# A change to a kernel

A Trainium2 kernel in raw Bass. Each change is traced through the code before it is run; then its result is given, and at the end why.

## The inputs

From the reference program:

~~~python
kernel_name = 'mk_adaln_ffn_d1_seqx_r2_6d2b80'
~~~

The reference program's inputs, by name, type and shape:

~~~text
x: float32 [4, 1024, 1024]
cond_2048: float32 [4, 1024]
L0_cond_W_ih: float32 [1024, 3072]
L0_cond_W_hh: float32 [1024, 3072]
L0_cond_b_ih: float32 [3072]
L0_cond_b_hh: float32 [3072]
L0_ffn_ln_gamma: float32 [1024]
L0_ffn_ln_beta: float32 [1024]
L0_ffn_spline_bases: float32 [64, 16, 16]
L0_ffn_spline_slopes: float32 [64, 16, 16]
L0_ffn_output_scale: float32 [64]
~~~

## The kernel

This version passes the check below. Parts that the changes do not touch are left out, as marked.

~~~python
import concourse.bass as bass
from concourse import mybir
from contextlib import ExitStack
F32 = mybir.dt.float32
F16 = mybir.dt.float16
BF16 = mybir.dt.bfloat16
I32 = mybir.dt.int32
ALU = mybir.AluOpType
ACT = mybir.ActivationFunctionType
AX = mybir.AxisListType
BATCH, SEQ, D = 4, 1024, 1024
P = 128
KB = D // P
CHUNKS = 16
LEN = SEQ // CHUNKS
TOKENS = BATCH * SEQ
SETS = 2
COLS = CHUNKS // SETS * BATCH
QUARTERS = P // COLS
QF = D // QUARTERS
JB = QF // COLS
QW = 3 * QF
RZ = 2 * QF
RECORD = QW + QF
POS = SETS * COLS
WARM_HEADS = 24
WARM_FULL = 20
WARM = WARM_HEADS + WARM_FULL
TILES = LEN // 2
W_SCALE, S_SCALE = 1024.0, 256.0
UNSCALE = 1.0 / (W_SCALE * S_SCALE)
# ... lines 32 to 37 left out
ENDS_TILES = ((0, EARLY), (EARLY, TILES - 2), (TILES - 2, TILES))
ENDS_STEPS = 15
ENDS_MOST = max(b - a for a, b in ENDS_TILES)
NT = 64
SLICE = D // NT
# ... lines 43 to 48 left out
NBLK = 8
BW = TOKENS // NBLK
TB = BW // P
CW = 512
CBLOCKS = 3 * D // CW
KX = 2
XPARTS = KB // KX
# ... lines 56 to 63 stand in the diff
        return ctx.enter_context(nc.semaphore(name))
# ... lines 65 to 74 stand in the diff
    slope_sign = sb("slope_sign", [NT, SLICE])
    acc = [ctx.enter_context(nc.psum_tensor(f"acc{i}", [P, CW], F32)) for i in range(BANKS)]
    sign_b = sb("sign_b", [P, D])
    w_loaded = [sem(f"w_loaded{i}") for i in range(2)]
    x_loaded = [sem(f"x_loaded{i}") for i in range(XPARTS)]
    x_hi_ready, x_lo_ready = sem("x_hi_ready"), sem("x_lo_ready")
    w_hi_ready, w_lo_ready = sem("w_hi_ready"), sem("w_lo_ready")
    acc_ready, acc_free = sem("acc_ready"), sem("acc_free")
    gi_stored = [sem(f"gi_stored{i}") for i in range(TB)]
    bias_loaded, bias_ready = sem("bias_loaded"), sem("bias_ready")
    slopes_loaded, slopes_summed, sign_ready = sem("slopes_loaded"), sem("slopes_summed"), sem("sign_ready")
# ... lines 86 to 91 stand in the diff
    with nc.Block() as block:
        @block.sync
        def _(sp):
            def load_w(j, src, m):
                if j >= 2:
                    sp.wait_ge(w_hi_ready, j - 1)
# ... lines 98 to 104 stand in the diff
                             x_rows[bass.ds(i, count)].rearrange("i q p f -> (i q p) f")).then_inc(rows_begun, 16)
            for j in range(2):
                load_w(j, W_ih, j)
                load_x(0, j * KX)
# ... lines 109 to 112 left out
            sp.dma_start(bias_row[:].rearrange("p q f -> p (q f)"), b_ih.broadcast_to([P, 3 * D])).then_inc(bias_loaded, 16)
            for q in range(QUARTERS):
                sp.dma_start(bias_h[:, q], b_hh[:, q * QW:q * QW + RZ].broadcast_to([P, RZ])).then_inc(bias_loaded, 16)
            for m in range(4, PIECES):
                load_w(m, W_ih, m)
            for q in range(QUARTERS):
                sp.dma_start(t["bias_hn"][q * COLS:(q + 1) * COLS, :],
                             b_hh[:, q * QW + RZ:(q + 1) * QW].broadcast_to([COLS, QF])).then_inc(rows_loaded, 16)
            sp.dma_start(slope_rows[:].rearrange("t j g -> t (j g)"), slopes[:]).then_inc(slopes_loaded, 16)
            sp.dma_start(t["gamma_s"][:], gamma.broadcast_to([P, D])).then_inc(rows_loaded, 16)
            sp.dma_start(t["beta_s"][:], beta.broadcast_to([P, D])).then_inc(rows_loaded, 16)
# ... lines 124 to 126 left out
            sp.wait_ge(x_hi_ready, XPARTS)
            sp.wait_ge(x_lo_ready, XPARTS)
            sp.sem_inc(wait_carrier, 1)
            for k in range(0, KB, KX):
                load_x(1, k)
            sp.wait_ge(sign_ready, 1)
            sp.dma_start(sign_dram[:], slope_sign[:]).then_inc(sign_stored, 16)
            sp.wait_ge(sign_stored, 16)
# ... lines 135 to 141 stand in the diff
                sp.sem_inc(wait_carrier, 1)
# ... lines 143 to 148 stand in the diff
            sp.wait_ge(rows_begun, (NBLK - 1) * 16)
        def split_w_hi(act, j, m):
            act.wait_ge(w_loaded[j % 2], 16 * (j // 2 + 1))
# ... lines 152 to 162 stand in the diff
                split_w_hi(act, m, m)
                split_x_hi(act, 0, 0, m * KX)
            for e in range(ACCS):
                if e + XPARTS < PIECES:
                    split_w_hi(act, e + XPARTS, e + XPARTS)
                if e == 19:
                    act.wait_ge(slopes_summed, 1)
                    nc.scalar.activation(slope_sign[:], slope_sum[:], ACT.Sign).then_inc(sign_ready, 1)
# ... lines 171 to 201 stand in the diff
            if not (first and cb == 0):
                dve.wait_ge(gi_stored[tb], n * (16 * CBLOCKS) + 16 * cb)
            nc.vector.scalar_tensor_tensor(out=out_stage[:, tb], in0=acc[e % BANKS][:], scalar=UNSCALE,
                                           in1=bias_row[:].rearrange("p q f -> p (q f)")[:, cb * CW:(cb + 1) * CW],
                                           op0=ALU.mult, op1=ALU.add).then_inc(acc_free, 1)
        @block.vector
        def _(dve):
# ... lines 209 to 213 left out
            nc.vector.tensor_tensor(bias_row[:, :, 0:RZ], bias_row[:, :, 0:RZ], bias_h[:], ALU.add).then_inc(bias_ready, 1)
            dve.wait_ge(bias_ready, 1)
            for e in range(ACCS):
                if e + XPARTS < PIECES:
                    split_w_lo(dve, e + XPARTS, e + XPARTS)
                if e == 18:
                    dve.wait_ge(slopes_loaded, 16)
                    nc.vector.tensor_reduce(slope_sum[:], slope_rows[:], AX.X, ALU.add).then_inc(slopes_summed, 1)
                if e >= 20:
                    split_x_lo(dve, 1, 1, (e - 20) * KX)
                evict(dve, 0, e, True)
# ... lines 225 to 239 stand in the diff
                nc.vector.memset(t["h"][:, s, 1], 0.0)
                nc.vector.memset(t["hi"][:, s], 0.0)
            nc.vector.memset(t["flag"][:], 1)
        @block.tensor
        def _(pe):
# ... lines 245 to 251 stand in the diff
                    last = nc.tensor.matmul(acc[e % BANKS][:], hi, wl, start=False, stop=k == KB - 1)
                return last
            def whole(n, u, e):
                pe.wait_ge(acc_free, n * ACCS + (e + 1))
                products(u, e, range(KB)).then_inc(acc_ready, 1)
            for e in range(TB):
                pe.wait_ge(acc_free, e + 1)
            for kp in range(XPARTS):
                pe.wait_ge(w_lo_ready, kp + 1)
                pe.wait_ge(x_lo_ready, kp + 1)
                for e in range(TB):
                    last = products(0, e, range(kp * KX, (kp + 1) * KX))
                    if kp == XPARTS - 1:
                        last.then_inc(acc_ready, 1)
            for e in range(TB, ACCS):
# ... lines 267 to 280 stand in the diff
    step(engine.tensor_copy(parts[0], src))
    step(engine.tensor_tensor(left[0], src, parts[0], ALU.subtract))
# ... lines 283 to 289 stand in the diff
        return ctx.enter_context(nc.psum_tensor(name, shape, dt))
    def sem(name):
        return ctx.enter_context(nc.semaphore(name))
    def set_sems(name):
        return [sem(f"{name}_{'ab'[s]}") for s in range(SETS)]
# ... lines 295 to 305 stand in the diff
    rz = sb("rz", [P, SETS, RZ])
    not_z = sb("not_z", [P, SETS, QF])
    rn = sb("rn", [P, SETS, QF])
    n_sum = sb("n_sum", [P, SETS, QF])
# ... lines 310 to 317 stand in the diff
    gap_beyond = sb("gap_beyond", [P, 1])
# ... lines 319 to 356 stand in the diff
        set_sems(n) for n in ("rz_sum_ready", "hn_ready", "rn_ready", "n_sum_ready", "z_old_ready", "new_n_ready", "h_ready", "turned"))
    rz_ready, not_z_ready, n_ready, hi_ready, lo_ready = (
        set_sems(n) for n in ("rz_ready", "not_z_ready", "n_ready", "hi_ready", "lo_ready"))
    saved_hi_ready, saved_lo_ready = set_sems("saved_hi_ready"), set_sems("saved_lo_ready")
    sums_stored, gi_kept, state_out_ready, state_stored, diff_seen = (
        set_sems(n) for n in ("sums_stored", "gi_kept", "state_out_ready", "state_stored", "diff_seen"))
    curves_loaded, split_step = sem("curves_loaded"), sem("split_step")
    h0_loaded, start_shifted, start_step, gap_step, gap_ready, gap_summed, pass_judged, first_judged = (
        sem(n) for n in ("h0_loaded", "start_shifted", "start_step", "gap_step", "gap_ready", "gap_summed",
                         "pass_judged", "first_judged"))
    y_begun, y_added, h_tok_loaded, sum_ready, mean_ready, square_ready, var_ready, rstd_ready, shift_ready = (
        sem(n) for n in ("y_begun", "y_added", "h_tok_loaded", "sum_ready", "mean_ready", "square_ready", "var_ready",
                         "rstd_ready", "shift_ready"))
    xhat_ready, scaled_ready, signed_ready, signs_ready, hit_ready, tile_id_ready, hit_turned, hit_t_ready, affine_ready = (
# ... lines 371 to 376 stand in the diff
    FULL, HEADS, KEPT, DIFFS, LAST = range(5)
    def pair_of(p, i):
        return p * TILES + i + WARM // 2
# ... lines 380 to 385 left out
    def whole(rows, tile):
        return rows[one(tile)].rearrange("o q p f -> (o q p) f")
# ... lines 388 to 399 left out
    with nc.Block() as block:
        def pe_products(s, w, state, first, closing):
            for bank, a, b in ((rz_bank[s], 0, RZ), (n_bank[s], RZ, QW)):
                for j in range(JB):
                    for q in range(QUARTERS):
                        last = nc.tensor.matmul(bank[q * COLS:(q + 1) * COLS, 0:b - a], state[:, s, j], w[:, j, q * QW + a:q * QW + b],
# ... lines 406 to 408 left out
        def pe_step(pe, it, u, seeds, mode=FULL):
            for s in range(SETS):
# ... lines 411 to 428 left out
                else:
                    pe_products(s, w_hi, hi, mode == HEADS, True)
                yield s
        def pe_run(pe, it, u, seeds, mode=FULL, after=(None, None)):
# ... lines 433 to 438 stand in the diff
            nc.tensor.transpose(hit_bank[0:NT, 0:P], hit[:], t["ident"][:]).then_inc(hit_turned, 1)
        def pe_affine(pe, p, batch):
# ... lines 441 to 443 left out
            for i in range(a, b):
                for part in range(3):
                    last = nc.tensor.matmul(affine[:, i], hits_t[:, i], t["affine_parts"][:, part], start=part == 0, stop=part == 2)
            last.then_inc(affine_ready, 1)
# ... lines 448 to 456 stand in the diff
            def one_pass(p, first):
                seeds = p + 2
                with pe.Fori(0, 2) as i:
# ... lines 460 to 466 left out
                if first:
                    pe.wait_ge(rows_split, 5)
# ... lines 469 to 484 left out
        def act_step(act, it, u, s, turns, mode=FULL, after_gates=None, after_tanh=None):
            n = steps_to(it, u)
            if mode == DIFFS:
                act.wait_ge(rz_done[s], n)
                nc.scalar.activation(rz[:, s], rz_bank[s][:], ACT.Sigmoid, scale=UNSCALE).then_inc(rz_ready[s], 1)
                nc.scalar.activation(not_z[:, s], rz_bank[s][:, QF:RZ], ACT.Sigmoid, scale=-UNSCALE).then_inc(not_z_ready[s], 1)
            else:
                act.wait_ge(rz_sum_ready[s], n)
                nc.scalar.activation(rz[:, s], sums[:, s, 0:RZ], ACT.Sigmoid).then_inc(rz_ready[s], 1)
                nc.scalar.activation(not_z[:, s], sums[:, s, QF:RZ], ACT.Sigmoid, scale=-1.0).then_inc(not_z_ready[s], 1)
            if after_gates:
                after_gates()
            act.wait_ge(n_sum_ready[s], n)
            nc.scalar.activation(n_act[:, s], n_sum[:, s], ACT.Tanh).then_inc(n_ready[s], 1)
            if after_tanh:
                after_tanh()
            if mode not in (DIFFS, LAST):
                act.wait_ge(turned[s], n + turns)
                nc.scalar.activation(hi[:, s], h_turned[:, s], ACT.Copy, scale=S_SCALE).then_inc(hi_ready[s], 1)
# ... lines 504 to 518 left out
        def act_squares(act, T):
# ... lines 520 to 522 left out
            nc.scalar.activation(xhat[:], h_tok[:], ACT.Square, bias=neg_mean[:], accum_out=square_sum[:]).then_inc(square_ready, 1)
# ... lines 524 to 527 left out
        def act_signs(act, T):
            act.wait_ge(signed_ready, T)
            nc.scalar.activation(signs[:], signed[:], ACT.Sign).then_inc(signs_ready, 1)
        def act_hit(act, T, tile):
            act.wait_ge(hit_turned, T + 1)
            nc.scalar.activation(hits_t[:, one(tile)].rearrange("t o p -> t (o p)"), hit_bank[0:NT, 0:P], ACT.Copy)\
              .then_inc(hit_t_ready, 1)
        @block.scalar
# ... lines 536 to 545 stand in the diff
                for u in range(2):
                    for s in range(SETS):
                        act_step(act, it, u, s, 0, after_tanh=lambda: act_save(act, it, u, s))
# ... lines 549 to 554 stand in the diff
                for u in range(2):
                    for s in range(SETS):
                        act_step(act, pair_of(p, 0), u, s, turns)
# ... lines 558 to 583 left out
                act_normalise(act, T, TILES - 1)
                act_hit(act, T - 1, TILES - 2)
# ... lines 586 to 592 stand in the diff
                dve.wait_ge(n_done[s], n)
                dve.wait_ge(rz_ready[s], n)
                nc.vector.scalar_tensor_tensor(out=rn[:, s], in0=n_bank[s][:, 0:QF], scalar=UNSCALE, in1=rz[:, s, 0:QF],
                                               op0=ALU.mult, op1=ALU.mult).then_inc(rn_ready[s], 1)
            else:
                dve.wait_ge(rz_done[s], n)
                dve.wait_ge(gi_loaded[s][u], it * 64 + 64)
                nc.vector.scalar_tensor_tensor(out=sums[:, s, 0:RZ], in0=rz_bank[s][:], scalar=UNSCALE, in1=gi[:, s, u, 0:RZ],
                                               op0=ALU.mult, op1=ALU.add).then_inc(rz_sum_ready[s], 1)
# ... lines 602 to 607 stand in the diff
            dve.wait_ge(rn_ready[s], n)
            if mode == DIFFS:
                dve.wait_ge(gi_loaded[s][u], it * 64 + 64)
# ... lines 611 to 616 stand in the diff
            dve.wait_ge(z_old_ready[s], n)
            dve.wait_ge(new_n_ready[s], n)
            if mode not in (HEADS, KEPT):
                dve.wait_ge(h_stored[s][u], it * 16 + (16 - pair_of(0, 0) * 16))
            nc.vector.tensor_tensor(h_new, new_n[:, s], z_old[:, s], ALU.add).then_inc(h_ready[s], 1)
            dve.wait_ge(h_ready[s], n)
            if mode == KEPT:
                dve.wait_ge(state_out_ready[s], it * 2 + (u + 1 - WARM_HEADS))
            nc.vector.transpose(flat(h_turned[:, s]), h_new).then_inc(turned[s], 1)
            if mode in (DIFFS, LAST):
                dve.wait_ge(turned[s], n + (seeds - 1))
# ... lines 628 to 670 left out
        def dve_ends(dve, p, batch, part):
# ... lines 672 to 705 left out
            else:
                step(13, nc.vector.tensor_tensor(hit_ends, hit_ends, miss[:, 0:n], ALU.subtract))
                step(14, nc.vector.tensor_reduce(batch_ends[:, 1], by_expert, AX.X, ALU.max))
                step(15, nc.vector.tensor_tensor(t["ends"][:, 1], batch_ends[:, 1], t["ends"][:, 1] if batch else batch_ends[:, 1], ALU.max))
        @block.vector
        def _(dve):
# ... lines 712 to 721 stand in the diff
            with dve.Fori(WARM_HEADS // 2, WARM // 2) as it:
                for u in range(2):
# ... lines 724 to 729 stand in the diff
                    dve.wait_ge(lo_ready[s], last + (p + 1))
                    if first:
# ... lines 732 to 734 left out
                if first:
                    nc.vector.tensor_copy(next_start[:, 1], h[:, 0, 1]).then_inc(start_step, 1)
                    dve.wait_ge(start_step, 1)
                    dve.wait_ge(start_shifted, 64)
                for s in range(SETS):
                    nc.vector.tensor_copy(h_start[:, s], next_start[:, s])
                    nc.vector.tensor_copy(h[:, s, 1], next_start[:, s])
                    nc.vector.transpose(flat(h_turned[:, s]), next_start[:, s]).then_inc(turned[s], 1)
# ... lines 743 to 745 left out
            def one_pass(p, first):
                seeds = p + 2
# ... lines 748 to 777 left out
                last = steps_to(pair_of(p, TILES - 1), 1)
# ... lines 779 to 847 left out
        def _(pool):
# ... lines 849 to 864 left out
            def one_pass(p, first):
# ... lines 866 to 874 left out
                with pool.Fori(2, TILES + 1) as i:
                    tile(i, True)
# ... lines 877 to 887 stand in the diff
                sp.sem_inc(wait_carrier, 1)
            sp.wait_ge(n_sum_ready[s], steps_to(it, u))
            sp.sem_inc(wait_carrier, 1)
        def store_sums(sp, it, s, u):
            record = sums_dram[bass.ds(it * 2 + (u - WARM_HEADS), 1), s].rearrange("o p f -> p (o f)")
            sp.wait_ge(gi_loaded[s][u], it * 64 + 64)
            sp.sem_inc(wait_carrier, 1)
# ... lines 895 to 901 stand in the diff
            sp.dma_start(states_dram[bass.ds(it * 2 + (u + 1 - WARM_HEADS), 1), s].rearrange("o p f -> p (o f)"), state_out[:, s])\
              .then_inc(state_stored[s], 16)
        def load_sums(sp, pos, s, u):
            sp.dma_start(gi[:, s, u], sums_dram[bass.ds(pos - DIFF_FROM, 1), s].rearrange("o p f -> p (o f)"))\
              .then_inc(gi_loaded[s][u], 64)
# ... lines 907 to 909 left out
        def store_h(sp, it, tile, s, u):
            sp.wait_ge(h_ready[s], steps_to(it, u))
            sp.sem_inc(wait_carrier, 1)
            at = (u * SETS + s) * COLS
# ... lines 914 to 932 left out
        def begin_y(sp, tile):
            sp.dma_start(whole(y_rows, tile), whole(x_rows, tile)).then_inc(y_begun, 16)
        @block.sync
        def _(sp):
            for s in range(SETS):
                sp.sem_inc(sums_stored[s], 16)
                sp.sem_inc(state_stored[s], 16)
# ... lines 940 to 953 stand in the diff
                for u in range(2):
                    for s in range(SETS):
                        store_sums(sp, it, s, u)
                        gi_used(sp, it, s, u, True)
# ... lines 958 to 963 stand in the diff
                            store_sums(sp, WARM // 2 - 1, s, u)
                        gi_used(sp, pair_of(p, -1), s, u, first)
                        load_gi(sp, u, s, u)
# ... lines 967 to 971 left out
                if first:
                    for s in range(SETS):
                        sp.wait_ge(sums_stored[s], (WARM_FULL + 1) * 16)
# ... lines 975 to 994 left out
                def rows(i, load):
                    def after(s, u):
# ... lines 997 to 1013 left out
def spline(nc, ctx, t, y_slices):
    def sb(name, shape, dt=F32):
        return ctx.enter_context(nc.sbuf_tensor(name, shape, dt))
    def sem(name):
        return ctx.enter_context(nc.semaphore(name))
    rows, hits_t, curve_parts, row_i, records = t["rows"], t["hits_t"], t["curve_parts"], t["row_i"], t["records"]
# ... lines 1020 to 1040 left out
    GROUPS, at = [], 0
    while at < TILES:
        GROUPS.append((at, min(at + (3 if len(GROUPS) % 2 else 4), TILES)))
        at = GROUPS[-1][1]
# ... lines 1045 to 1048 left out
    ends_turned, row_step, rows_split, tok_ready, tok_known, curve_ready, curve_used = (
        sem(n) for n in ("ends_turned", "row_step", "rows_split2", "tok_ready", "tok_known", "curve_ready", "curve_used"))
    math_step, delta_ready, added = (sem(n) for n in ("math_step", "delta_ready", "added"))
    def curves_of(g):
        a, b = GROUPS[g]
        first = 4 * (g % 2)
        return curve_bank[:, first:first + b - a].rearrange("p i (j c g) -> p (i j) c g", c=2, g=GRID)
    with nc.Block() as block:
# ... lines 1057 to 1084 left out
        def _(dve):
# ... lines 1086 to 1097 left out
            def cells(n):
                a, b = CELLS[n]
                s = slice(a, b)
                scale, tile_id, low, high = (per_tok[:, s, f] for f in range(4))
# ... lines 1102 to 1171 left out
def program(nc, xT, x_rows, h0, W_ih, W_hh, b_ih, b_hh, gamma, beta, gamma_t, beta_t, slopes, tables, out_scale, y):
    gi_dram = nc.dram_tensor("gi_scratch", [TOKENS, 3 * D], F32, kind="Internal").ap()
# ... lines 1174 to 1179 stand in the diff
            "w_hi": ([P, KB, 3 * D], F16), "w_lo": ([P, KB, 3 * D], F16),
            "h": ([P, SETS, 2, QF], F32), "hi": ([P, SETS, JB, COLS], F16),
            "flag": ([1, 1], I32), "bias_hn": ([P, QF], F32),
            "gamma_s": ([P, D], F32), "beta_s": ([P, D], F32),
# ... lines 1184 to 1209 stand in the diff
           L0_ffn_spline_bases, L0_ffn_spline_slopes, L0_ffn_output_scale):
    import numpy as np
# ... lines 1212 to 1243 left out
~~~

## The check

Each version is built for the chip and then run in the instruction-level simulator with its race detector on. The run must end, and the outputs must be finite and agree with the reference within bounds. A version can fail by a data race, a semaphore race, a deadlock, NaN or inf, wrong values, a read of memory that it has not written, or a refusal by the build. The simulator fills memory that was never written with NaN and refuses most reads of bytes that still belong to an earlier tile.

## Change 1, to the kernel above

~~~diff
--- before.py
+++ after.py
@@ -56,8 +56,11 @@
 PIECES = CBLOCKS * XPARTS
 ACCS = CBLOCKS * TB
 BANKS = 8
+EARLY_BLOCKS = NBLK - 1
+RING = 4
+LATE_STEPS = KB // SETS
 def input_product(nc, ctx, t, W_ih, W_hh, b_ih, b_hh, xT, gi_dram, slopes, gamma, beta, gamma_t, beta_t,
-                  out_scale, sign_dram, x_rows, hs_dram):
+                  out_scale, sign_dram, x_rows, hs_dram, late_w):
     def sb(name, shape, dt=F32):
         return ctx.enter_context(nc.sbuf_tensor(name, shape, dt))
     def sem(name):
@@ -65,10 +68,10 @@
     w_hi, w_lo = t["w_hi"], t["w_lo"]
     wstage = sb("wstage", [P, 2, KX, CW])
     xstage = sb("xstage", [P, KB, BW])
-    x_hi = sb("x_hi", [P, 2, KB, BW], F16)
-    x_lo = sb("x_lo", [P, 2, KB, BW], F16)
+    x_even = sb("x_even", [P, 2, KB, BW], F16)
+    x_hi, x_lo = ([x_even[:, part], t["x_keep"][:, part]] for part in range(2))
     out_stage = sb("out_stage", [P, TB, CW])
-    bias_row = sb("bias_row", [P, QUARTERS, QW])
+    bias_row = t["bias_row"]
     bias_h = sb("bias_h", [P, QUARTERS, RZ])
     slope_rows = sb("slope_rows", [NT, SLICE, GRID])
     slope_sum = sb("slope_sum", [NT, SLICE])
@@ -86,6 +89,7 @@
     wait_carrier = sem("wait_carrier")
     rows_begun = sem("rows_begun")
     sign_stored, rows_loaded, rows_ready = sem("sign_stored"), sem("rows_loaded"), sem("rows_ready")
+    late_w_stored = sem("late_w_stored")
     def w_piece(w, m):
         cb, kp = divmod(m, XPARTS)
         return w[:, kp * KX:(kp + 1) * KX, cb * CW:(cb + 1) * CW]
@@ -98,7 +102,8 @@
                     sp.wait_ge(w_lo_ready, j - 1)
                 sp.dma_start(wstage[:, j % 2], w_piece(src.rearrange("(k p) n -> p k n", p=P), m)).then_inc(w_loaded[j % 2], 16)
             def load_x(n, k):
-                sp.dma_start(xstage[:, k:k + KX], xT.rearrange("(k p) n -> p k n", p=P)[:, k:k + KX, bass.ds(n * BW, BW)])\
+                at = 0 if isinstance(n, int) and n == EARLY_BLOCKS else n * BW + BW
+                sp.dma_start(xstage[:, k:k + KX], xT.rearrange("(k p) n -> p k n", p=P)[:, k:k + KX, bass.ds(at, BW)])\
                   .then_inc(x_loaded[k // KX], 16)
             def begin_rows(i, count):
                 sp.dma_start(hs_dram[bass.ds(i, count)].rearrange("i q p f -> (i q p) f"),
@@ -135,7 +140,13 @@
             sp.dma_start(sign_b[:], sign_dram.rearrange("t j -> (t j)").rearrange("(a n) -> a n", a=1).broadcast_to([P, D]))\
               .then_inc(rows_loaded, 16)
             begin_rows(0, 2)
-            with sp.Fori(1, NBLK - 1) as n:
+            sp.wait_ge(w_hi_ready, PIECES)
+            sp.wait_ge(w_lo_ready, PIECES)
+            for k in range(KB):
+                for part, w in enumerate((w_hi, w_lo)):
+                    sp.dma_start(late_w[k, :, :, part],
+                                 w[:, k].rearrange("p (c f) -> p c f", f=CW)).then_inc(late_w_stored, 16)
+            with sp.Fori(1, EARLY_BLOCKS - 1) as n:
                 sp.wait_ge(x_hi_ready, n * XPARTS + XPARTS)
                 sp.sem_inc(wait_carrier, 1)
                 sp.wait_ge(x_lo_ready, n * XPARTS + XPARTS)
@@ -143,6 +154,11 @@
                 for k in range(0, KB, KX):
                     load_x(n + 1, k)
                 begin_rows(n * 5 - 3, 5)
+            sp.wait_ge(x_hi_ready, EARLY_BLOCKS * XPARTS)
+            sp.wait_ge(x_lo_ready, EARLY_BLOCKS * XPARTS)
+            for k in range(0, KB, KX):
+                load_x(EARLY_BLOCKS, k)
+            begin_rows(27, 5)
             for m in range(PIECES):
                 load_w(PIECES + m, W_hh, m)
             sp.wait_ge(rows_loaded, 10 * 16)
@@ -152,11 +168,11 @@
             nc.scalar.activation(w_piece(w_hi, m), wstage[:, j % 2], ACT.Copy, scale=W_SCALE).then_inc(w_hi_ready, 1)
         def split_x_hi(act, n, buf, k):
             act.wait_ge(x_loaded[k // KX], n * 16 + 16)
-            nc.scalar.activation(x_hi[:, buf, k:k + KX], xstage[:, k:k + KX], ACT.Copy, scale=S_SCALE).then_inc(x_hi_ready, 1)
+            nc.scalar.activation(x_hi[buf][:, k:k + KX], xstage[:, k:k + KX], ACT.Copy, scale=S_SCALE).then_inc(x_hi_ready, 1)
         def store_gi(act, n, e):
             cb, tb = divmod(e, TB)
             act.wait_ge(acc_free, n * ACCS + (BANKS + e + 1))
-            act.dma_start(gi_dram[bass.ds(n * BW + tb * P, P), cb * CW:(cb + 1) * CW], out_stage[:, tb]).then_inc(gi_stored[tb], 16)
+            act.dma_start(gi_dram[bass.ds(n * BW + (BW + tb * P), P), cb * CW:(cb + 1) * CW], out_stage[:, tb]).then_inc(gi_stored[tb], 16)
         @block.scalar
         def _(act):
             for m in range(XPARTS):
@@ -171,31 +187,38 @@
                     for k in range(0, KB, KX):
                         split_x_hi(act, 1, 1, k)
                 store_gi(act, 0, e)
-            with act.Fori(1, NBLK - 1, 2) as n:
+            def act_block(n, buf):
+                for e in range(ACCS):
+                    if e == 8:
+                        act.wait_ge(acc_ready, n * ACCS)
+                        act.sem_inc(wait_carrier, 1)
+                        for k in range(0, KB, KX):
+                            split_x_hi(act, n + 1, buf, k)
+                    store_gi(act, n, e)
+            with act.Fori(1, EARLY_BLOCKS - 2, 2) as n:
                 for u in range(2):
-                    for e in range(ACCS):
-                        if e == 8:
-                            act.wait_ge(acc_ready, (n + u) * ACCS)
-                            act.sem_inc(wait_carrier, 1)
-                            for k in range(0, KB, KX):
-                                split_x_hi(act, n + u + 1, u, k)
-                        store_gi(act, n + u, e)
+                    act_block(n + u, u)
+            act_block(EARLY_BLOCKS - 2, 0)
+            act.wait_ge(acc_ready, (EARLY_BLOCKS - 1) * ACCS)
+            for k in range(0, KB, KX):
+                split_x_hi(act, EARLY_BLOCKS, 1, k)
+            act.wait_ge(late_w_stored, 16 * 2 * KB)
             for cb in range(CBLOCKS):
                 for tb in range(TB):
-                    store_gi(act, NBLK - 1, cb * TB + tb)
-                act.wait_ge(acc_ready, (NBLK - 1) * ACCS + (cb + 1) * TB)
+                    store_gi(act, EARLY_BLOCKS - 1, cb * TB + tb)
+                act.wait_ge(acc_ready, (EARLY_BLOCKS - 1) * ACCS + (cb + 1) * TB)
                 for kp in range(XPARTS):
                     split_w_hi(act, PIECES + cb * XPARTS + kp, cb * XPARTS + kp)
             for b in range(TB):
-                act.wait_ge(gi_stored[b], 16 * NBLK * CBLOCKS)
+                act.wait_ge(gi_stored[b], 16 * EARLY_BLOCKS * CBLOCKS)
         def split_w_lo(dve, j, m):
             dve.wait_ge(w_hi_ready, j + 1)
             nc.vector.scalar_tensor_tensor(out=w_piece(w_lo, m), in0=wstage[:, j % 2], scalar=W_SCALE,
                                            in1=w_piece(w_hi, m), op0=ALU.mult, op1=ALU.subtract).then_inc(w_lo_ready, 1)
         def split_x_lo(dve, n, buf, k):
             dve.wait_ge(x_hi_ready, n * XPARTS + (k // KX + 1))
-            nc.vector.scalar_tensor_tensor(out=x_lo[:, buf, k:k + KX], in0=xstage[:, k:k + KX], scalar=S_SCALE,
-                                           in1=x_hi[:, buf, k:k + KX], op0=ALU.mult, op1=ALU.subtract).then_inc(x_lo_ready, 1)
+            nc.vector.scalar_tensor_tensor(out=x_lo[buf][:, k:k + KX], in0=xstage[:, k:k + KX], scalar=S_SCALE,
+                                           in1=x_hi[buf][:, k:k + KX], op0=ALU.mult, op1=ALU.subtract).then_inc(x_lo_ready, 1)
         def evict(dve, n, e, first):
             cb, tb = divmod(e, TB)
             dve.wait_ge(acc_ready, n * ACCS + (e + 1))
@@ -225,15 +248,20 @@
             dve.wait_ge(rows_loaded, 10 * 16)
             nc.vector.tensor_tensor(t["gamma_s"][:], t["gamma_s"][:], sign_b[:], ALU.mult)
             nc.vector.tensor_tensor(t["beta_s"][:], t["beta_s"][:], sign_b[:], ALU.mult).then_inc(rows_ready, 1)
-            with dve.Fori(1, NBLK - 1, 2) as n:
+            def dve_block(n, buf):
+                for e in range(ACCS):
+                    if 12 <= e < 12 + XPARTS:
+                        split_x_lo(dve, n + 1, buf, (e - 12) * KX)
+                    evict(dve, n, e, False)
+            with dve.Fori(1, EARLY_BLOCKS - 2, 2) as n:
                 for u in range(2):
-                    for e in range(ACCS):
-                        if 12 <= e < 12 + XPARTS:
-                            split_x_lo(dve, n + u + 1, u, (e - 12) * KX)
-                        evict(dve, n + u, e, False)
+                    dve_block(n + u, u)
+            dve_block(EARLY_BLOCKS - 2, 0)
             for cb in range(CBLOCKS):
                 for tb in range(TB):
-                    evict(dve, NBLK - 1, cb * TB + tb, False)
+                    evict(dve, EARLY_BLOCKS - 1, cb * TB + tb, False)
+                    if cb == 0:
+                        split_x_lo(dve, EARLY_BLOCKS, 1, tb * KX)
                 for kp in range(XPARTS):
                     split_w_lo(dve, PIECES + cb * XPARTS + kp, cb * XPARTS + kp)
             for s in range(SETS):
@@ -245,7 +273,7 @@
             def products(u, e, ks):
                 cb, tb = divmod(e, TB)
                 for k in ks:
-                    hi, lo = x_hi[:, u, k, tb * P:(tb + 1) * P], x_lo[:, u, k, tb * P:(tb + 1) * P]
+                    hi, lo = x_hi[u][:, k, tb * P:(tb + 1) * P], x_lo[u][:, k, tb * P:(tb + 1) * P]
                     wh, wl = w_hi[:, k, cb * CW:(cb + 1) * CW], w_lo[:, k, cb * CW:(cb + 1) * CW]
                     nc.tensor.matmul(acc[e % BANKS][:], hi, wh, start=k == 0, stop=False)
                     nc.tensor.matmul(acc[e % BANKS][:], lo, wh, start=False, stop=False)
@@ -267,14 +295,15 @@
                 if e % TB == 0:
                     pe.wait_ge(w_lo_ready, (e // TB + 1) * XPARTS)
                 whole(0, 0, e)
-            with pe.Fori(1, NBLK - 1, 2) as n:
+            with pe.Fori(1, EARLY_BLOCKS - 2, 2) as n:
                 for u in range(2):
                     pe.wait_ge(x_lo_ready, n * XPARTS + (u + 1) * XPARTS)
                     for e in range(ACCS):
                         whole(n + u, 1 - u, e)
-            pe.wait_ge(x_lo_ready, NBLK * XPARTS)
-            for e in range(ACCS):
-                whole(NBLK - 1, 1, e)
+            for u in range(2):
+                pe.wait_ge(x_lo_ready, (EARLY_BLOCKS - 1 + u) * XPARTS)
+                for e in range(ACCS):
+                    whole(EARLY_BLOCKS - 2 + u, 1 - u, e)
 TILE_UNIT, CLUSTER_UNIT = 64, 272
 ROW_SCALE, ROW_ID, ROW_EXT, ROW = 2 * SLICE, 2 * SLICE + 1, 2 * SLICE + 2, 2 * SLICE + 4
 def split_exactly(engine, eng, parts, left, src, step):
@@ -283,7 +312,7 @@
     step(engine.tensor_copy(parts[1], left[0]))
     step(engine.tensor_tensor(left[1], left[0], parts[1], ALU.subtract))
     return engine.tensor_copy(parts[2], left[1])
-def recurrence(nc, ctx, t, h0, gi_dram, sums_dram, states_dram, hs_dram, x_rows, y_rows, tables):
+def recurrence(nc, ctx, t, h0, gi_dram, sums_dram, states_dram, hs_dram, x_rows, y_rows, tables, late_w):
     def sb(name, shape, dt=F32):
         return ctx.enter_context(nc.sbuf_tensor(name, shape, dt))
     def pb(name, shape, dt=F32):
@@ -295,11 +324,29 @@
     def slot_sems(name):
         return [[sem(f"{name}_{'ab'[s]}{u}") for u in range(2)] for s in range(SETS)]
     w_hi, w_lo, h, hi, flag = t["w_hi"], t["w_lo"], t["h"], t["hi"], t["flag"]
+    x_late, bias_row, late_ring = t["x_keep"], t["bias_row"], t["late_ring"]
+    late_out = sb("late_out", [P, TB, CW])
+    rows_room = x_late[:].rearrange("p a k n -> p (a k n)").bitcast(F32)
+    h_tok, xhat, signed = (rows_room[:, i * D:(i + 1) * D] for i in range(3))
+    h_start, next_start = (rows_room[:, 3 * D + i * SETS * QF:3 * D + (i + 1) * SETS * QF].rearrange("p (s f) -> p s f", s=SETS)
+                           for i in range(2))
+    out_room = late_out[:].rearrange("p b f -> p (b f)")
+    miss = out_room[:, 0:ENDS_MOST * NT].rearrange("p (i t) -> p i t", t=NT)
+    normal = out_room[:, ENDS_MOST * NT:ENDS_MOST * (NT + SLICE)].rearrange("p (i j) -> p i j", j=SLICE)
+    at = ENDS_MOST * (NT + SLICE)
+    batch_ends = out_room[:, at:at + 2 * NT].rearrange("p (e t) -> p e t", e=2)
+    scores, tkeys, keys, hit, hit_ids = (out_room[:, at + i * NT:at + (i + 1) * NT] for i in range(2, 7))
+    tok_ends = out_room[:, at + 7 * NT:at + 7 * NT + 2 * ENDS_MOST].rearrange("p (e i) -> p e i", e=2)
+    pick_now = out_room[:, at + 7 * NT + 2 * ENDS_MOST:at + 7 * NT + 2 * ENDS_MOST + SLICE]
+    affine_left = xhat[0:NT, D // 2:D // 2 + 4 * SLICE].rearrange("t (a f) -> t a f", a=2)
+    bias_room = bias_row[:].rearrange("p q f -> p (q f)")
+    saved = bias_room[:, 0:SETS * QW].bitcast(F16).rearrange("p (s a f) -> p s a f", s=SETS, a=2)
+    hits = bias_room[:, SETS * QW:SETS * QW + TILES * NT // 2].bitcast(BF16).rearrange("p (i t) -> p i t", t=NT)
+    signs = bias_room[:, SETS * QW + TILES * NT // 2:SETS * QW + TILES * NT // 2 + D // 2].bitcast(BF16)
     lo = sb("lo", [P, SETS, JB, COLS], F16)
     h_turned = sb("h_turned", [P, SETS, JB, COLS])
     gi = sb("gi", [P, SETS, 2, RECORD])
     sums = sb("sums", [P, SETS, QW])
-    saved = sb("saved", [P, SETS, 2, QW], F16)
     saved_in = [[gi[:, s, u, 0:QW].bitcast(F16).rearrange("p (a f) -> p a f", a=2) for u in range(2)] for s in range(SETS)]
     warm_state = sb("warm_state", [P, SETS, 2, QF])
     state_out = warm_state[:, :, 0]
@@ -310,8 +357,6 @@
     n_act = sb("n_act", [P, SETS, QF])
     z_old = sb("z_old", [P, SETS, QF])
     new_n = n_sum
-    h_start = sb("h_start", [P, SETS, QF])
-    next_start = sb("next_start", [P, SETS, QF])
     gap_all = rn
     gap = sb("gap", [P, 1])
     gap_over = sb("gap_over", [P, 1])
@@ -319,38 +364,25 @@
     diff_norm2 = sb("diff_norm2", [P, SETS, WARM_FULL + 1])
     diff_both = sb("diff_both", [P, WARM_FULL + 1])
     diff_worst = sb("diff_worst", [P, 1])
-    h_tok = sb("h_tok", [P, D])
-    xhat = sb("xhat", [P, D])
-    signed = sb("signed", [P, D])
-    signs = sb("signs", [P, D], BF16)
     row_sum = sb("row_sum", [P, 1])
     neg_mean = sb("neg_mean", [P, 1])
     square_sum = sb("square_sum", [P, 1])
     var_eps = sb("var_eps", [P, 1])
-    scores = sb("scores", [P, NT])
-    tkeys = sb("tkeys", [P, NT])
     csums = sb("csums", [P, CLUSTERS])
-    keys = sb("keys", [P, NT])
     best = sb("best", [P, 1])
-    hit = sb("hit", [P, NT])
-    hit_ids = sb("hit_ids", [P, NT])
     tile_id = sb("tile_id", [P, 1])
     row_f = sb("row_f", [P, 1])
-    pick_now = sb("pick_now", [P, SLICE])
     row_now = sb("row_now", [P, 1], I32)
-    affine_left = sb("affine_left", [NT, 2, 2 * SLICE])
-    normal = sb("normal", [P, ENDS_MOST, SLICE])
-    tok_ends = sb("tok_ends", [P, 2, ENDS_MOST])
-    miss = sb("miss", [P, ENDS_MOST, NT])
-    ends_hit = saved[:].rearrange("p s a f -> p (s a f)").bitcast(F32)[:, 0:ENDS_MOST * NT].rearrange("p (i t) -> p i t", t=NT)
-    batch_ends = sb("batch_ends", [P, 2, NT])
+    ends_hit = bias_room[:, 0:ENDS_MOST * NT].rearrange("p (i t) -> p i t", t=NT)
     curves, *curves_left = (a[0:NT, 0:2 * SLICE * GRID] for a in (xhat, signed, h_tok))
-    rstd, shift, hits, hits_t = t["rstd"], t["shift"], t["hits"], t["hits_t"]
+    rstd, shift, hits_t = t["rstd"], t["shift"], t["hits_t"]
     rz_bank = [pb(f"rz_bank{s}", [P, 512]) for s in range(SETS)]
     n_bank = [pb(f"n_bank{s}", [P, 512]) for s in range(SETS)]
     hit_bank = pb("hit_bank", [P, 512])
     misc_bank = pb("misc_bank", [P, 512])
     affine = pb("affine", [P, TILES, 2 * SLICE])
+    affine_banks = affine[:].rearrange("p i f -> p (i f)")
+    late_acc = [hit_bank[:], misc_bank[:], affine_banks[:, 0:512], affine_banks[:, 512:1024]]
     gi_loaded, warm_state_loaded, h_stored = (slot_sems(n) for n in ("gi_loaded", "warm_state_loaded", "h_stored"))
     rz_done, n_done = set_sems("rz_done"), set_sems("n_done")
     rz_sum_ready, hn_ready, rn_ready, n_sum_ready, z_old_ready, new_n_ready, h_ready, turned = (
@@ -371,6 +403,9 @@
         sem(n) for n in ("xhat_ready", "scaled_ready", "signed_ready", "signs_ready", "hit_ready", "tile_id_ready", "hit_turned",
                          "hit_t_ready", "affine_ready"))
     wait_carrier = sem("wait_carrier2")
+    late_loaded = [sem(f"late_loaded{i}") for i in range(RING)]
+    late_free, late_stored = ([sem(f"{n}{i}") for i in range(TB)] for n in ("late_free", "late_stored"))
+    late_used, late_done = sem("late_used"), sem("late_done")
     row_known, hit_kept, picked, pick_kept = (sem(n) for n in ("row_known", "hit_kept", "picked", "pick_kept"))
     route_step, rows_split, ends_step = sem("route_step"), sem("rows_split"), sem("ends_step")
     ROUTE_STEPS = 5
@@ -433,6 +468,22 @@
             for s in pe_step(pe, it, u, seeds, mode):
                 if after[s]:
                     after[s]()
+        def pe_late(pe, cb, k):
+            pe.wait_ge(late_loaded[k % RING], cb * (KB // RING * 16) + (k // RING * 16 + 16))
+            pe.sem_inc(wait_carrier, 1)
+            wh, wl = late_ring[:, k % RING, 0], late_ring[:, k % RING, 1]
+            for tb in range(TB):
+                if k == 0:
+                    pe.wait_ge(late_free[tb], cb + 1)
+                    pe.sem_inc(wait_carrier, 1)
+                x_hi, x_lo = (x_late[:, part, k, tb * P:(tb + 1) * P] for part in range(2))
+                nc.tensor.matmul(late_acc[tb], x_hi, wh, start=k == 0, stop=False)
+                nc.tensor.matmul(late_acc[tb], x_lo, wh, start=False, stop=False)
+                last = nc.tensor.matmul(late_acc[tb], x_hi, wl, start=False, stop=k == KB - 1)
+                if k == KB - 1:
+                    last.then_inc(late_done, 1)
+            if k < KB - 1:
+                last.then_inc(late_used, 1)
         def pe_turn(pe, T):
             pe.wait_ge(hit_ready, T)
             pe.sem_inc(wait_carrier, 1)
@@ -448,9 +499,14 @@
         @block.tensor
         def _(pe):
             pe.sem_inc(hit_turned, 1)
-            with pe.Fori(0, WARM_HEADS // 2) as it:
-                for u in range(2):
-                    pe_run(pe, it, u, 1, HEADS)
+            def heads(cb):
+                for i in range(LATE_STEPS):
+                    pe_run(pe, cb * 2 + i // 2, i % 2, 1, HEADS,
+                           after=tuple((lambda k=i * SETS + s: pe_late(pe, cb, k)) for s in range(SETS)))
+            with pe.Fori(0, CBLOCKS) as cb:
+                heads(cb)
+            for tb in range(TB):
+                pe.wait_ge(late_free[tb], CBLOCKS + 1)
             with pe.Fori(WARM_HEADS // 2, WARM // 2) as it:
                 for u in range(2):
                     pe_run(pe, it, u, 1)
@@ -536,10 +592,12 @@
         def _(act):
             for s in range(SETS):
                 act.sem_inc(hi_ready[s], 1)
-            with act.Fori(0, WARM_HEADS // 2) as it:
-                for u in range(2):
+            with act.Fori(0, CBLOCKS) as cb:
+                for i in range(LATE_STEPS):
                     for s in range(SETS):
-                        act_step(act, it, u, s, 0, HEADS)
+                        act_step(act, cb * 2 + i // 2, i % 2, s, 0, HEADS)
+            for tb in range(TB):
+                act.wait_ge(late_free[tb], CBLOCKS + 1)
             for s in range(SETS):
                 act_keep(act, WARM_HEADS // 2 - 1, 1, s)
             with act.Fori(WARM_HEADS // 2, WARM // 2) as it:
@@ -549,6 +607,8 @@
                         act_keep(act, it, u, s)
             def one_pass(p, first):
                 turns = p + 1
+                if first:
+                    act.wait_ge(rows_split, 5)
                 for s in range(SETS):
                     act.wait_ge(turned[s], steps_to(pair_of(p, -1), 1) + turns)
                     nc.scalar.activation(hi[:, s], h_turned[:, s], ACT.Copy, scale=S_SCALE).then_inc(hi_ready[s], 1)
@@ -586,7 +646,14 @@
                 act_signs(act, T)
                 act_hit(act, T, TILES - 1)
             passes(act, one_pass)
-        def dve_step(dve, it, u, s, seeds, mode=FULL):
+        def dve_late(dve, cb, tb):
+            dve.wait_ge(late_done, cb * TB + (tb + 1))
+            dve.sem_inc(wait_carrier, 1)
+            dve.wait_ge(late_stored[tb], cb * 16 + 16)
+            dve.sem_inc(wait_carrier, 1)
+            nc.vector.scalar_tensor_tensor(out=late_out[:, tb], in0=late_acc[tb], scalar=UNSCALE, in1=bias_room[:, bass.ds(cb * CW, CW)],
+                                           op0=ALU.mult, op1=ALU.add).then_inc(late_free[tb], 1)
+        def dve_step(dve, it, u, s, seeds, mode=FULL, after_sums=None, after_old=None):
             n = steps_to(it, u)
             h_old, h_new = h[:, s, 1 - u], h[:, s, u]
             if mode == DIFFS:
@@ -602,6 +669,8 @@
                 dve.wait_ge(n_done[s], n)
                 nc.vector.scalar_tensor_tensor(out=sums[:, s, RZ:QW], in0=n_bank[s][:, 0:QF], scalar=UNSCALE, in1=t["bias_hn"][:],
                                                op0=ALU.mult, op1=ALU.add).then_inc(hn_ready[s], 1)
+                if after_sums:
+                    after_sums()
                 dve.wait_ge(rz_ready[s], n)
                 dve.wait_ge(hn_ready[s], n)
                 nc.vector.tensor_tensor(rn[:, s], sums[:, s, RZ:QW], rz[:, s, 0:QF], ALU.mult).then_inc(rn_ready[s], 1)
@@ -611,6 +680,8 @@
             nc.vector.tensor_tensor(n_sum[:, s], rn[:, s], gi[:, s, u, QW:RECORD] if mode == DIFFS else gi[:, s, u, RZ:QW], ALU.add)\
               .then_inc(n_sum_ready[s], 1)
             nc.vector.tensor_tensor(z_old[:, s], rz[:, s, QF:RZ], h_old, ALU.mult).then_inc(z_old_ready[s], 1)
+            if after_old:
+                after_old()
             dve.wait_ge(not_z_ready[s], n)
             dve.wait_ge(n_ready[s], n)
             nc.vector.tensor_tensor(new_n[:, s], not_z[:, s], n_act[:, s], ALU.mult).then_inc(new_n_ready[s], 1)
@@ -712,10 +783,18 @@
             for s in range(SETS):
                 for u in range(2):
                     dve.sem_inc(h_stored[s][u], 16)
-            with dve.Fori(0, WARM_HEADS // 2) as it:
-                for u in range(2):
+            for tb in range(TB):
+                dve.sem_inc(late_free[tb], 1)
+                dve.sem_inc(late_stored[tb], 16)
+            with dve.Fori(0, CBLOCKS) as cb:
+                for i in range(LATE_STEPS):
                     for s in range(SETS):
-                        dve_step(dve, it, u, s, 1, HEADS)
+                        if i * SETS + s < KB - 1:
+                            dve_step(dve, cb * 2 + i // 2, i % 2, s, 1, HEADS)
+                        else:
+                            dve_step(dve, cb * 2 + i // 2, i % 2, s, 1, HEADS, lambda: dve_late(dve, cb, 0), lambda: dve_late(dve, cb, 1))
+                            dve_late(dve, cb, 2)
+                            dve_late(dve, cb, 3)
             for s in range(SETS):
                 dve_low(dve, s, WARM_HEADS + 1)
                 dve.sem_inc(lo_ready[s], WARM_HEADS)
@@ -724,6 +803,8 @@
                     for s in range(SETS):
                         dve_step(dve, it, u, s, 1, KEPT)
             dve.wait_ge(h0_loaded, 64)
+            for tb in range(TB):
+                dve.wait_ge(late_stored[tb], (CBLOCKS + 1) * 16)
             def begin(p, first):
                 last = steps_to(pair_of(p, -1), 1)
                 for s in range(SETS):
@@ -877,11 +958,12 @@
                 pool_keep(pool, p * TILES + TILES, TILES - 1)
                 pool_pick(pool, p * TILES + TILES, TILES - 1)
             passes(pool, one_pass)
-        def gi_rows(pos, s, q, a, b):
-            return gi_dram[bass.ds(pos * POS + s * COLS, COLS), q * QW + a:q * QW + b]
+        def load_late(sp, cb, k):
+            sp.dma_start(late_ring[:, k % RING], late_w[k, :, bass.ds(cb, 1)].rearrange("p o a f -> p (o a) f"))\
+              .then_inc(late_loaded[k % RING], 16)
         def load_gi(sp, pos, s, u):
-            for q in range(QUARTERS):
-                sp.dma_start(gi[q * COLS:(q + 1) * COLS, s, u, 0:QW], gi_rows(pos, s, q, 0, QW)).then_inc(gi_loaded[s][u], 16)
+            sp.dma_start(gi[:, s, u, 0:QW], gi_dram[bass.ds(pos * POS + s * COLS, COLS)].rearrange("c (q f) -> q c f", q=QUARTERS))\
+              .then_inc(gi_loaded[s][u], 64)
         def gi_used(sp, it, s, u, kept=False):
             if kept:
                 sp.wait_ge(gi_kept[s], it * 32 + (u * 16 + 16 - WARM_HEADS * 16))
@@ -895,7 +977,7 @@
             sp.dma_start(record[:, QW:RECORD], gi[:, s, u, RZ:QW]).then_inc(gi_kept[s], 16)
             sp.wait_ge(saved_lo_ready[s], it * 2 + (u + 1 - WARM_HEADS))
             sp.sem_inc(wait_carrier, 1)
-            sp.dma_start(record[:, 0:QW], saved[:, s].rearrange("p a f -> p (a f)").bitcast(F32)).then_inc(sums_stored[s], 16)
+            sp.dma_start(record[:, 0:QW], bias_room[:, s * QW:(s + 1) * QW]).then_inc(sums_stored[s], 16)
         def store_state(sp, it, s, u):
             sp.wait_ge(state_out_ready[s], it * 2 + (u + 2 - WARM_HEADS))
             sp.sem_inc(wait_carrier, 1)
@@ -940,14 +1022,31 @@
             for u in range(2):
                 for s in range(SETS):
                     load_gi(sp, LEN - WARM + u, s, u)
+            for k in range(RING):
+                load_late(sp, 0, k)
+            def heads(cb, last):
+                for i in range(LATE_STEPS):
+                    for s in range(SETS):
+                        it, u, k = cb * 2 + i // 2, i % 2, i * SETS + s
+                        gi_used(sp, it, s, u)
+                        load_gi(sp, it * 2 + (LEN - WARM + 2 + u), s, u)
+                        if k < KB - RING or not last:
+                            if k < KB - 1:
+                                sp.wait_ge(late_used, cb * (KB - 1) + (k + 1))
+                            else:
+                                sp.wait_ge(late_done, cb * TB + TB)
+                            sp.sem_inc(wait_carrier, 1)
+                            load_late(sp, cb + (k + RING) // KB, (k + RING) % KB)
+                for tb in range(TB):
+                    sp.wait_ge(late_free[tb], cb + 2)
+                    sp.sem_inc(wait_carrier, 1)
+                    sp.dma_start(gi_dram[tb * P:(tb + 1) * P, bass.ds(cb * CW, CW)], late_out[:, tb]).then_inc(late_stored[tb], 16)
+            with sp.Fori(0, CBLOCKS - 1) as cb:
+                heads(cb, False)
+            heads(CBLOCKS - 1, True)
             sp.dma_start(curves, tables[:]).then_inc(curves_loaded, 16)
             for q in range(QUARTERS):
                 sp.dma_start(next_start[q * COLS:q * COLS + BATCH, 0], h0[q]).then_inc(h0_loaded, 16)
-            with sp.Fori(0, WARM_HEADS // 2) as it:
-                for u in range(2):
-                    for s in range(SETS):
-                        gi_used(sp, it, s, u)
-                        load_gi(sp, it * 2 + (LEN - WARM + 2 + u), s, u)
             for s in range(SETS):
                 store_state(sp, WARM_HEADS // 2 - 1, s, 1)
             with sp.Fori(WARM_HEADS // 2, WARM // 2 - 1) as it:
@@ -958,6 +1057,9 @@
                         load_gi(sp, it * 2 + (LEN - WARM + 2 + u), s, u)
                         store_state(sp, it, s, u)
             def one_pass(p, first):
+                if first:
+                    for tb in range(TB):
+                        sp.wait_ge(late_stored[tb], (CBLOCKS + 1) * 16)
                 for u in range(2):
                     for s in range(SETS):
                         if first:
@@ -1174,6 +1276,7 @@
     sums_dram = nc.dram_tensor("sums_scratch", [WARM_FULL, SETS, P, RECORD], F32, kind="Internal").ap()
     states_dram = nc.dram_tensor("states_scratch", [WARM_FULL + 1, SETS, P, QF], F32, kind="Internal").ap()
     hs_dram = nc.dram_tensor("hs_scratch", [TILES, QUARTERS, P, QF], F32, kind="Internal").ap()
+    late_w = nc.dram_tensor("late_w_scratch", [KB, P, CBLOCKS, 2, CW], F16, kind="Internal").ap()
     sign_dram = nc.dram_tensor("sign_scratch", [NT, SLICE], F32, kind="Internal").ap()
     with ExitStack() as ctx:
         shapes = {
@@ -1184,26 +1287,27 @@
             "ident": ([P, P], F32), "ident_sum": ([P, P], F16), "ones": ([P, P], F32), "neg_half": ([P, 1], F32),
             "tile_ramp": ([P, NT], F32), "tile_ids": ([P, NT], F32),
             "token_row": ([P, TILES], F32), "rows": ([NT, ROW], F32),
+            "x_keep": ([P, 2, KB, BW], F16), "bias_row": ([P, QUARTERS, QW], F32),
         }
         t = {n: ctx.enter_context(nc.sbuf_tensor(n, s, d)) for n, (s, d) in shapes.items()}
         t["const_made"] = ctx.enter_context(nc.semaphore("const_made"))
         constants(nc, t)
         with ExitStack() as phase:
             input_product(nc, phase, t, W_ih, W_hh, b_ih, b_hh, xT, gi_dram, slopes, gamma, beta, gamma_t, beta_t,
-                          out_scale, sign_dram, x_rows, hs_dram)
+                          out_scale, sign_dram, x_rows, hs_dram, late_w)
         t["picks"] = ctx.enter_context(nc.sbuf_tensor("picks", [P, TILES, SLICE], F32))
         t["rstd"] = ctx.enter_context(nc.sbuf_tensor("rstd", [P, TILES], F32))
         t["shift"] = ctx.enter_context(nc.sbuf_tensor("shift", [P, TILES], F32))
         t["row_i"] = ctx.enter_context(nc.sbuf_tensor("row_i", [P, TILES], I32))
         t["affine_parts"] = ctx.enter_context(nc.sbuf_tensor("affine_parts", [NT, 3, 2 * SLICE], BF16))
-        t["hits"] = ctx.enter_context(nc.sbuf_tensor("hits", [P, TILES, NT], BF16))
         t["records"] = ctx.enter_context(nc.sbuf_tensor("records", [P, TILES, SLICE], F32))
         t["ends"] = ctx.enter_context(nc.sbuf_tensor("ends", [P, 2, NT], F32))
-        t["hits_t"] = ctx.enter_context(nc.sbuf_tensor("hits_t", [NT, TILES, P], BF16))
+        t["late_ring"] = ctx.enter_context(nc.sbuf_tensor("late_ring", [P, RING, 2, CW], F16))
+        t["hits_t"] = t["late_ring"][0:NT].rearrange("t r a f -> t (r a f)").bitcast(BF16).rearrange("t (i p) -> t i p", p=P)
         t["curve_parts"] = ctx.enter_context(nc.sbuf_tensor("curve_parts", [NT, 3, 2 * SLICE * GRID], BF16))
         with ExitStack() as phase:
             recurrence(nc, phase, t, h0, gi_dram, sums_dram, states_dram, hs_dram, x_rows,
-                       y, tables)
+                       y, tables, late_w)
         with ExitStack() as phase:
             spline(nc, phase, t, y.rearrange("i q p (k j) -> (i q p k) j", j=SLICE))
 def kernel(x, cond_2048, L0_cond_W_ih, L0_cond_W_hh, L0_cond_b_ih, L0_cond_b_hh, L0_ffn_ln_gamma, L0_ffn_ln_beta,
~~~

### Trace

1. Hunks in order.
 - Constants: EARLY_BLOCKS=7, RING=4, LATE_STEPS=4. `late_w` becomes an argument.
 - Buffers: `x_hi`/`x_lo` become lists over `x_even` and `x_keep`. `bias_row` becomes persistent. `late_w_stored` is new.
 - SP: `load_x` offset shifted by BW, with block 7 at 0. 16 stores to `late_w`. Fori(1,6), then a tail.
 - ACT, DVE, PE: blocks 0..6 make gi, and block 7 is only split.
 - Recurrence buffers: `rows_room`, `out_room` and `bias_room` aliases. `late_acc` lies over hit, misc and affine banks.
 - `pe_late`, `dve_late`, `load_late`; heads loops now Fori over 6 `cb`. New waits on `late_free`, `late_stored`, `rows_split`.
 - `load_gi` becomes one DMA with increment 64. The curves and h0 loads move behind the heads.
 - `program`: `late_w`, `x_keep`, `bias_row`, `late_ring`; `hits_t` is a view of the ring.

2. Block coverage. `at = n * BW + BW`: block 0 loads tokens 512..1023, block 6 loads 3584..4095, block 7 loads 0..511. `store_gi` uses the same offset, so rows 512..4095 are written in phase 1. SP's loop n=1..5 loads blocks 2..6. Row copies are 2 + 5*5 + 5 = 32 tiles in 7 DMAs, matching `(NBLK - 1) * 16`.

3. Buffer parity. ACT's Fori(1,5,2) gives n=1,3. Block n+u splits the next block into buf u, so block 2 goes to 0, 3 to 1, 4 to 0, 5 to 1. `act_block(5, 0)` puts block 6 in buf 0, and block 7 goes to buf 1, `x_keep`. PE reads block 5 from `1 - u` = 1 and block 6 from 0. Its tail waits are x_lo_ready 24 and 28, exactly blocks 0..5 and 0..6. Block 7 overwrites `x_keep` after `acc_ready` 144, when block 5 is finished. The DVE half follows x_hi_ready 28+part+1.

4. Can xstage be reloaded too early? SP waits for x_hi_ready 28 and x_lo_ready 28 before loading block 7. ACT waits for x_loaded 7*16+16=128, the eighth load. Those 28s come from work inside ACT and DVE block 5, which needs no block-7 load, so no cycle forms.

5. `late_w` against W_hh. SP waits for 24 on both w counters, then stores `w[:, k]` as [P,6,512] into `late_w[k, :, :, part]`, the same shape. ACT waits for 16*2*8=256 before the first W_hh split. DVE's overwrite of w_lo follows w_hi_ready 25, which comes after that wait. This also publishes the DRAM data before phase 2.

6. Ring counts. Slot k%4 gets two loads per cb. PE waits for cb*32 + 16 or 32. SP reloads slot k after late_used cb*7+k+1, or for k=7 after late_done cb*4+4. Middle trip cb=2, k=5: SP waits for late_used 20, then loads (3,1) into slot 1. The last heads reloads only k=0..3, fetching 4..7. Each semaphore has one DMA in flight. The source [P,1,2,512] folds to [P,2,512], equal to the ring slot.

7. Do the heads deadlock at k=7? PE runs step k=7, then `pe_late` 7; its weights were issued at SP step 3. DVE's `after_sums` sits behind `n_done`, and its late_done wait is met by PE without any DVE result in between. `late_stored[tb]` for cb-1 was issued before SP entered cb. SP's `gi_used` at k=7 needs n_sum, which DVE produces after eviction 0; eviction 0 needs nothing later from SP. PE's next k=0 waits for late_free cb+2 and finds the four evictions already in DVE order. No circle.

8. Evictions. Initial late_free 1 and late_stored 16 come from DVE. Eviction cb requires late_stored cb*16+16; SP's store requires late_free cb+2. Final values are 7 and 112, the values in `CBLOCKS + 1` and `(CBLOCKS + 1) * 16`. DVE's wait at 16 can be met only by its own increment, since the first DMA follows late_free 2. SP waits for 112 before `load_gi` of positions 0 and 1. Heads positions run 20..45, rows from 1280, so they never touch late rows.

9. PSUM. rz 2, n 2, hit, misc and affine 2 (32*32 fp32 = 4 KiB) make 8 banks. The four `late_acc` entries are four whole banks. DVE reading tb=0 while PE writes tb=1 uses different banks, which the Trainium skill's PSUM page permits. Each bank holds one open group, started at k=0 and ended at k=7.

10. `rows_room`: 2*8*512 fp16 is 4096 fp32: three rows of 1024, then 512 and 512, exact. Curves and h0 now arrive after SP saw late_free 7 on all tb, so PE's x reads are over. `bias_room`: saved 0..1535, hits 1536..2559, signs 2560..3071, exact. ACT waits for late_free 7 before `act_keep` and `act_save`, so bias reads precede saved writes. `hits_t` needs 32*128 = 4096 halfwords, exactly the ring; ACT's wait orders it.

11. `out_room` holds 2048 words. The uses end at 82*ENDS_MOST+464, fitting up to ENDS_MOST=19. The least possible is 15, ending at 1694. EARLY is left out. DVE waits for `late_stored` 112 before using it.

12. Could `affine_left`, now inside xhat, be written while PE still reads x_late? The pool prologue is left out, so its order relative to `curves_loaded` cannot be read. The start of the vector, scalar and tensor blocks is printed and none waits for curves, so moving that load cannot block the heads. ACT's new `rows_split` wait shields xhat from the other side.

13. `load_gi`. Destination [128,768]; source "c (q f) -> q c f" is [4,32,768]. Element order agrees: partition q*32+c gets row c, quarter q. The SBUF side steps partitions only in dim 0, as the Trainium skill's DMA page demands. The increment of 64 already occurs in `load_sums`, and the waits `it * 64 + 64` keep their meaning. Is a rank mismatch accepted? Nothing printed settles it; the skill describes DMAs whose two sides have differently split dims, so the hardware form exists.

14. Operands of the late product: fp16 [128,128] by [128,512], scalar UNSCALE, one PSUM input and one SBUF input on DVE. Legal, and the same arithmetic as `evict`. The bias slice at cb*512 is the same column order.

15. SBUF in phase 2. Added: 16+12+8+8 = 44 KiB. Removed: saved 6, starts 4, token rows 12, signs 2, small ones about 2, hits 4, hits_t 8, ends scratch about 5. Growth is near 1 KiB; the total cannot be formed.

16. Weighing. No printed line gives a fault. The remaining risks are the unequal-rank DMA, the unseen pool prologue against `affine_left`, and the hidden EARLY. The riskiest visible access, reusing `x_keep` for curves and h0, is closed by `sp.wait_ge(late_free[tb], cb + 2)`. The forecast is a pass.

Verdict before the run: it passes the check (chance of passing: 70 in 100).

### Result

The version passed the check. It also gave the right result on a Trainium2 chip.

## Why change 1 passed

A near version failed with a data race:

~~~text
RaceCondition: Single-core race (core 0)
WRITE(x_keep) without proper synchronization with prior op READ(x_keep) which is Pool instruction #24, but this WRITE is only synchronized with Pool instructions through #20.
Prior Instruction I-14416 :  PL TensorTensor wait:S[rows_split]>=3 out=[dt.float32@x_keep_set+1568:[[4096, 64], [1, 32]]] in=[dt.float32@x_keep_set+1536:[[4096, 64], [1, 32]], dt.bfloat16@affine_parts_set+32:[[96, 64], [1, 32]]] op=AluOpType.subtract  update:S[rows_split]++1
[cut]
~~~

From that version to this one:

~~~diff
--- before.py
+++ after.py
@@ -608,4 +608,6 @@
             def one_pass(p, first):
                 turns = p + 1
+                if first:
+                    act.wait_ge(rows_split, 5)
                 for s in range(SETS):
                     act.wait_ge(turned[s], steps_to(pair_of(p, -1), 1) + turns)
~~~

The riskiest overlay is `affine_left`. It was its own tensor, `sb("affine_left", ...)`, and the change makes it `xhat[0:NT, D // 2:...]` inside `x_keep`. `xhat` starts at word 1024 and `affine_left` at 1536, with its second half at 1568. Those are the `in` and `out` offsets of the Pool subtract in the message. That subtract waits for `rows_split` 3 and is the fourth of the five instructions of `split_exactly`.

ACT writes the same room, for example in `nc.scalar.activation(xhat[:], h_tok[:], ACT.Square, ...)`. The line that orders ACT behind the split is `act.wait_ge(rows_split, 5)` under `if first:`. The near version lacks only that wait. Its message reports a write to `x_keep` synchronized with Pool only through #20, while the read is #24. The writing instruction is cut off; likely it is ACT's `xhat` write.

The rule, from the message and the Trainium skill's account of independent engines, is that overlapping accesses on two engines, at least one of them a write, need a semaphore chain. PE's own `pe.wait_ge(rows_split, 5)` did not give ACT one. Before the change the separate tensor removed the conflict. The passing version also ran correctly on a chip; the near version on a chip is not run.

The trace in hindsight. The forecast was right. Step 12 came closest: it asked about `affine_left` in `xhat` and noted that ACT's `rows_split` wait shields it. It did not count the five split instructions or place words 1536 and 1568.

Step 16 says "The riskiest visible access, reusing `x_keep` for curves and h0"; the run of the near version shows ACT against Pool's split in `xhat` as a real risk, closed by `act.wait_ge(rows_split, 5)`, not by `late_free`.

Step 1 says "heads loops now Fori over 6 `cb`"; SP has `sp.Fori(0, CBLOCKS - 1)`, 5 trips, then one straight call.

Steps 11, 12 and 15 rested partly on left-out lines, and step 13 left the rank question open. The pass settles these for the build and simulator: the DMA form, the space and the ordering are accepted.

To carry over. When separate scratch tensors become views of one buffer, list each engine that writes the shared bytes and check at least that its first write waits for the last step of every other engine's earlier use, here all five split instructions on Pool; its own earlier use, DMAs included, often needs a wait too.
